# A change to a kernel

A Trainium2 kernel in raw Bass. Each change is traced through the code before it is run; then its result is given, and at the end why.

## The inputs

From the reference program:

~~~python
kernel_name = 'mk_gnn_preln_d4_gnn_r16_f4b2e1'
~~~

The reference program's inputs, by name, type and shape:

~~~text
x: float32 [6250, 128]
src: int32 [200000]
dst: int32 [200000]
edge_attr_16: float32 [200000, 16]
edge_type_8: int32 [200000]
L0_gnn_W_l: float32 [128, 128]
L0_gnn_b_l: float32 [128]
L0_gnn_W_r: float32 [128, 128]
L1_gnn_coeff: float32 [8, 2]
L1_gnn_W: float32 [3, 128, 128]
L1_gnn_h_bias: float32 [128]
L1_gnn_loop_weight: float32 [128, 128]
L2_gnn_Wq: float32 [128, 128]
L2_gnn_bq: float32 [128]
L2_gnn_Wk: float32 [128, 128]
L2_gnn_bk: float32 [128]
L2_gnn_Wv: float32 [128, 128]
L2_gnn_bv: float32 [128]
L2_gnn_We: float32 [16, 128]
L2_gnn_Wskip: float32 [128, 128]
L2_gnn_bskip: float32 [128]
L2_gnn_Wbeta: float32 [384, 1]
~~~

## The kernel

This version passes the check below. Parts that the changes do not touch are left out, as marked.

~~~python
import concourse.bass as bass
from concourse import mybir
from concourse.alu_op_type import AluOpType as ALU
from contextlib import ExitStack
F32 = mybir.dt.float32
I32 = mybir.dt.int32
U16 = mybir.dt.uint16
BF16 = mybir.dt.bfloat16
F16 = mybir.dt.float16
ACT = mybir.ActivationFunctionType
AX = mybir.AxisListType
ENGINE = mybir.EngineType
P = 128
N, D, E = 6250, 128, 200000
NB = -(-N // P)
NT = N - (NB - 1) * P
HEADS, HC, ED = 4, 32, 16
RELS, BASES = 8, 2
EP, EC = P, 1564
EH = EP // 2
C0, C1 = 1563, 1562
NBIN = NB + 1
G = 8
TILES = -(-(E // P + NB) // (2 * G)) * 2 * G
GROUPS = TILES // G
ITERS = GROUPS // 2
WD, CS = 4, 2 + ED
WS = CS + 1
QE = HEADS * ED
QW = D + QE + HEADS
CQ = EC // 4
K = 16
GC = 4
DEALS = EC // GC
GB = 4
RING = 4
TRASH = RING * P
CT = P // K
SPANS = -(-TILES // P)
CHUNKS = SPANS * CT
NOWHERE = DEALS * P
LIFT = 1 << 14
LOW = 64
BINS = 64
ATTR = 17
LB = 7
GAP = 256
CODE = 512
# ... lines 49 to 54 stand in the diff
    def __init__(self, eng, sem):
        self.eng, self.sem, self.n = eng, sem, 0
    def link(self, ins):
        ins.then_inc(self.sem, 1)
        self.n += 1
        self.eng.wait_ge(self.sem, self.n)
def wide(stat, rows=NB):
    return stat.unsqueeze(2).to_broadcast([P, rows, D])
def part_of(r):
    return slice(r * LB, (r + 1) * LB)
def norm_moments(nc, chain, moments, stat, src, r, var_ready):
    here = part_of(r)
    for b in range(r * LB, (r + 1) * LB):
        last = nc.vector.bn_stats(moments[:, b, :], src[:, b, :])
    chain.link(last)
    part = lambda n: moments[:, here, n:n + 1].rearrange("p b a -> p (b a)")
    nc.vector.tensor_tensor(stat[:, 0, here], part(1), part(4), ALU.add)
    nc.vector.tensor_tensor(stat[:, 1, here], part(1), part(4), ALU.subtract)
    chain.link(nc.vector.tensor_tensor(stat[:, 3, here], part(2), part(5), ALU.add))
    chain.link(nc.vector.scalar_tensor_tensor(stat[:, 2, here], stat[:, 1, here], D / 4.0, stat[:, 1, here], ALU.mult, ALU.mult))
    nc.vector.tensor_tensor(stat[:, 2, here], stat[:, 2, here], stat[:, 3, here], ALU.add).then_inc(var_ready, 1)
    chain.link(nc.vector.tensor_scalar(stat[:, 0, here], stat[:, 0, here], 0.5, None, ALU.mult))
def norm_centre(nc, dve, chain, stat, src, tmp, r, root_ready, centred):
    here = part_of(r)
    dve.wait_ge(root_ready, r + 1)
    chain.link(nc.vector.reciprocal(stat[:, 1, here], stat[:, 3, here]))
    for b in range(r * LB, (r + 1) * LB):
        last = nc.vector.tensor_scalar(tmp[:, b, :], src[:, b, :], stat[:, 0, b:b + 1], stat[:, 1, b:b + 1], ALU.subtract, ALU.mult)
    last.then_inc(centred, 1)
def norm_root(nc, act, stat, eps, r, var_ready, root_ready):
    act.wait_ge(var_ready, r + 1)
    nc.scalar.activation(stat[:, 3, part_of(r)], stat[:, 2, part_of(r)], ACT.Sqrt, bias=eps[:, 0:1], scale=1.0 / D).then_inc(root_ready, 1)
def norm_relu(nc, act, dst, tmp, r, centred, ready):
    act.wait_ge(centred, r + 1)
    nc.scalar.activation(dst[:, part_of(r), :], tmp[:, part_of(r), :], ACT.Relu).then_inc(ready, 1)
def norm_store(sp, table, h, ready, stored):
    rows = table.rearrange("(r b p) d -> r p b d", b=LB, p=P)
    for r in range(NB // LB):
        sp.wait_ge(ready, r + 1)
        sp.dma_start(rows[r], h[:, r * LB:(r + 1) * LB, :]).then_inc(stored, 16)
    sp.wait_ge(stored, 16 * (NB // LB))
def edge_halves(flat):
    return ((slice(0, EH), C0, flat[0:EH * C0].rearrange("(p c) -> p c", c=C0)),
            (slice(EH, EP), C1, flat[EH * C0:E].rearrange("(p c) -> p c", c=C1)))
def for_pads(write):
    write(slice(0, EP), slice(C0, EC))
    return write(slice(EH, EP), slice(C1, C0))
def blocks_of(nc, engine, table, first, count, below=NB):
    _, values = nc.values_load_multi_w_load_instructions(
        table[0:1, bass.ds(first, count)], engines=(engine,), min_val=0, max_val=below - 1,
        skip_runtime_bounds_check_because="the sort writes block numbers below NB, and tiles below TILES")
    return values
def build(nc, x_in, src_in, dst_in, ea_in, et_in, wl_in, bl_in, wr_in, coeff_in, w1_in, hb_in, loop_in,
          wq_in, bq_in, wk_in, bk_in, wv_in, bv_in, we_in, wskip_in, bskip_in, wbeta_in, out):
    h_tab = nc.dram_tensor("h_tab", (NB * P, D), F32).ap()
    kv_tab = nc.dram_tensor("kv_tab", (NB * P, 2 * D), F32).ap()
    dealt_dst = nc.dram_tensor("dealt_dst", (TRASH * K + TILES * P, WD), BF16).ap()
    staged = nc.dram_tensor("staged", (NOWHERE + P, K * WS), I32).ap()
    by_src = nc.dram_tensor("by_src", (TILES * P, WS), I32).ap()
    by_dst = dealt_dst[TRASH * K:, :]
    with ExitStack() as keep:
        first_done = keep.enter_context(nc.semaphore("first_done"))
        sent_dst, sent_src = ([keep.enter_context(nc.semaphore(f"sent_{name}{r}")) for r in range(RING)] for name in ("dst", "src"))
        def sb(name, shape, dt=F32, where=keep):
            return where.enter_context(nc.sbuf_tensor(name, list(shape), dt))
        def ranks_of(name, where):
            return (sb(f"chunk_{name}", [P, EC], F32, where), sb(f"slot_{name}", [P, EC], F32, where),
                    sb(f"first_{name}", [BINS, DEALS + 1], F32, where), sb(f"open_{name}", [BINS, DEALS], F32, where))
        x = sb("x", [P, NB, D])
        h = sb("h", [P, NB, D])
        tmp = sb("tmp", [P, NB, D])
        stat = sb("stat", [P, 4, NB])
        moments = sb("moments", [P, NB, 6])
        ident = sb("ident", [P, P])
        place = sb("place", [P, P])
        minus = sb("minus", [P, P])
        before = sb("before", [P, P], F16)
        blk_dst = sb("blk_dst", [1, TILES], I32)
        blk_src = sb("blk_src", [1, TILES], I32)
        ends_src = sb("ends_src", [1, NB], I32)
        code = sb("guard_code", [P, NB, 1])
        rep_row = sb("guard_row", [P, NB, 1], I32)
        rep = sb("guard_edge", [P, NB, WS], I32)
# ... lines 138 to 140 left out
        with ExitStack() as edges:
            ranks_src = ranks_of("src", edges)
            words_src = sb("words_src", [P, EC, 2], F32, edges)
            chunk_row = sb("chunk_row", [P, CHUNKS], I32, edges)
            with ExitStack() as others:
                ranks_dst = ranks_of("dst", others)
                words_dst = sb("words_dst", [P, EC, WD], BF16, others)
                shift = [sb(f"shift_{part}", [BINS, DEALS], BF16, others) for part in ("high", "low")]
                ends, rises = ([sb(f"{name}_{part}", [BINS, DEALS + 1], F16, others) for part in ("high", "low")] for name in ("ends", "rises"))
                owner = sb("owner", [BINS, TILES], F16, others)
                chunk_no = sb("chunk_no", [P, CHUNKS], F32, others)
                done_with = rank_phase(nc, x_in, src_in, dst_in, et_in, x, h, tmp, moments, stat, ident, place, minus, before, lane, blk_dst, blk_src,
                                       ends_src, eps, trash, ranks_dst, ranks_src, words_dst, words_src, h_tab, by_dst, staged, first_done,
                                       shift, ends, rises, owner, chunk_no)
                done_with = deal_phase(nc, ranks_dst, shift, words_dst, place, trash, dealt_dst, sent_dst, done_with,
                                       ends, rises, owner, chunk_no, chunk_row)
            with ExitStack() as sums0:
                acc = sb("acc0", [P, NB, D + 1], F32, sums0)
                w_raw, bias0 = sb("w_raw", [P, 2, D], F32, sums0), sb("bias0", [P, D], F32, sums0)
                done_with = sum_deal_phase(nc, acc, place, blk_dst, by_dst, h_tab, ranks_src, words_src, ea_in, tmp, staged, sent_src, done_with,
                               x, bias0, w_raw, wl_in, bl_in, wr_in)
                mean_phase(nc, acc, x, h, tmp, moments, stat, ident, eps, w_raw, h_tab, words_src, chunk_row, staged, by_src, done_with)
        with ExitStack() as sums1:
            acc = sb("acc1", [P, NB, 2 * D], F32, sums1)
            acc3 = acc[:].rearrange("p b c -> p (b c)")[:, 0:NB * D].rearrange("p (b c) -> p b c", c=D)
            of = Weights(nc, sums1)
            flat = tmp[:].rearrange("p b d -> p (b d)")
            scan = [flat[:, n * TILES:(n + 1) * TILES].unsqueeze(2) for n in range(3)]
            relation_phase(nc, acc, x, scan, place, minus, lane, ident, blk_dst, blk_src, by_dst, by_src, h_tab, coeff_in, of,
                           (w1_in, hb_in, loop_in, wq_in, bq_in, wk_in, bk_in, wv_in, bv_in, we_in, wskip_in, bskip_in, wbeta_in))
            with ExitStack() as heads:
                qtab = sb("qtab", [P, NB, QW], F32, heads)
                skip = tmp
                zs = sb("zs", [P, NB], F32, heads)
                project_phase(nc, acc, x, h, tmp, moments, stat, ident, eps, of, scan + [ends_src], code, kv_tab, qtab, skip, zs,
                              by_src, rep_row, rep)
                att = acc[:].rearrange("p b c -> p (b c)")[:, 0:NB * (D + HEADS)].rearrange(
                    "p (b c) -> p b c", c=D + HEADS)
                attend_phase(nc, acc, att, qtab, h, rep, x, skip, ident, place, blk_src, by_src, kv_tab, moments, stat)
                beta_phase(nc, att, skip, zs, x, h, qtab[:, :, 0:D], moments, stat, eps, of.wz[:], h_tab)
            sum_phase(nc, "l3", acc3, minus, blk_src, by_src, h_tab)
            final_phase(nc, acc3, x, ident, out)
def rank_phase(nc, x_in, src_in, dst_in, et_in, x, h, tmp, moments, stat, ident, place, minus, before, lane,
               blk_dst, blk_src, ends_src, eps, trash, ranks_dst, ranks_src, words_dst, words_src, h_tab, by_dst, staged, first_done,
               shift, ends, rises, owner, chunk_no):
    with ExitStack() as own:
        sb = lambda name, shape, dt=F32: own.enter_context(nc.sbuf_tensor(name, list(shape), dt))
        done_with = []
        def sem(name):
            done_with.append(own.enter_context(nc.semaphore(name)))
            return done_with[-1]
        chunk_dst, slot_dst, chunk_src, slot_src = ranks_dst[0], ranks_dst[1], ranks_src[0], ranks_src[1]
        src_i = sb("src_i", [P, EC], I32)
        dst_i, et_i = chunk_src[:].bitcast(I32), slot_src[:].bitcast(I32)
        bin_dst, bin_src = sb("bin_dst", [P, EC], BF16), sb("bin_src", [P, EC], BF16)
        after_zero = h[:].rearrange("p b d -> p (b d)")[:, TILES * WD // 2:]
        onehot = [sb(f"onehot{s}", [P, EC], F16)[:] for s in range(2)]
        onehot += [after_zero[:, t * EC // 2:(t + 1) * EC // 2].bitcast(F16) for t in range(BINS_AHEAD - 2)]
        room = tmp[:].rearrange("p b d -> p (b d)")
        cnt, run = room[0:BINS, 0:EC], room[0:BINS, EC:2 * EC]
        int_a, int_b = (room[:, k * EC:(k + 1) * EC].bitcast(I32) for k in (2, 3))
        start = sb("start", [BINS, EC], F16)
        last_row, last_lift, bin_no = sb("last_row", [BINS, P], F16), sb("last_lift", [BINS, P], F16), sb("bin_no", [BINS, 1])
        from_last = sb("from_last", [P, BINS], BF16)
        halves_of_a = room[0:BINS, 2 * EC:3 * EC].bitcast(F16)
        row_eq = halves_of_a[:, 0:EC]
        row_value, row_sel = room[0:BINS, 0:EC], room[0:BINS, 3 * EC:4 * EC].bitcast(F16)[:, 0:EC]
        bins = sb("bins", [P, BINS])
        twice = sb("twice", [P, 2 * BINS], F16)
        lower = sb("lower", [BINS, BINS])
        tcol = sb("tcol", [BINS, 4])
        tint = sb("tint", [BINS, 3], I32)
        upto = sb("upto", [BINS, DEALS + 1], I32)
        whole = sb("whole", [BINS, DEALS + 1])
        more = sb("more", [BINS, DEALS])
        back = sb("back", [BINS, DEALS])
        away = [sb(f"away{n}", [BINS, DEALS], I32) for n in range(3)]
        lane_bits = sb("lane_bits", [P, 2], I32)
        tile_no = sb("tile_no", [BINS, TILES], F16)
        lists = sb("lists", [BINS, DEALS + 1])
        stages = sb("stages", [BINS, DEALS + 1])
        rest = sb("rest", [BINS, 1])
        beyond = sb("beyond", [BINS, 1])
        line, rise = sb("line", [BINS, DEALS + 1]), sb("rise", [BINS, DEALS + 1], I32)
        high = sb("high", [BINS, DEALS + 1], I32)
        reached = sb("reached", [BINS, TILES], BF16)
        real = sb("real", [BINS, 1], BF16)
        zeros16 = sb("zeros16", [P, CQ], F16)
        first_idx, first_row = sb("first_idx", [P, 1], I32), sb("first_row", [P, D])
        banks = [own.enter_context(nc.psum_tensor(f"sort_ps{s}", [P, 4, 512], F32)) for s in range(2)]
        zero = h[:].rearrange("p b d -> p (b d)")[:, 0:TILES * WD // 2].bitcast(I32)
        x_loaded, idx_loaded, et_loaded, zeroed = sem("x_loaded"), sem("idx_loaded"), sem("et_loaded"), sem("zeroed")
        consts, built, zero_ready, x_padded = sem("consts"), sem("const_chain"), sem("zero_ready"), sem("x_padded")
        steps = sem("sort_steps")
        oh_ready = [sem(f"onehot_ready{s}") for s in range(2)]
        oh_used = [sem(f"onehot_used{s}") for s in range(2)]
        slot_used = [sem(f"slot_used{s}") for s in range(2)]
        mask_ready, mask_used, start_ready = sem("mask_ready"), sem("mask_used"), sem("start_ready")
        start_row_ready = [sem(f"start_row_ready{t}") for t in range(BINS_AHEAD)]
        row_bins_ready, row_sel_ready, row_found = sem("row_bins_ready"), sem("row_sel_ready"), sem("row_found")
        cnt_ready, tiles_ready, base_ready = sem("cnt_ready"), sem("tiles_ready"), sem("base_ready")
        more_ready, first_ready, firsts_read = sem("more_ready"), sem("first_ready"), sem("firsts_read")
        reached_ready, blk_ready, blk_used = sem("reached_ready"), sem("blk_ready"), sem("blk_used")
        var_ready, root_ready, h_ready, h_stored = sem("var0"), sem("root0"), sem("h0_ready"), sem("h0_stored")
        centred = sem("centred0")
        ZD, ZS = TILES * WD, K * WS
        ZEROS = 16 * 2
        SERVED = (-(-NB // 2), NB // 2)
        with nc.Block() as block:
            @block.sync
            def _(sp):
                for to, of, loaded in ((dst_i, dst_in, idx_loaded), (src_i[:], src_in, idx_loaded), (et_i, et_in, et_loaded)):
                    for rows_, n, flat in edge_halves(of):
                        sp.dma_start(to[rows_, 0:n], flat).then_inc(loaded, 16)
                sp.wait_ge(x_padded, 1)
                sp.dma_start(x[:, 0:NB - 1, :], x_in[0:(NB - 1) * P, :].rearrange("(b p) d -> p b d", p=P)).then_inc(x_loaded, 16)
                sp.dma_start(x[0:NT, NB - 1, :], x_in[(NB - 1) * P:N, :]).then_inc(x_loaded, 16)
                sp.wait_ge(zero_ready, 1)
                dst_flat = by_dst.rearrange("(p r) w -> p (r w)", p=P)
                sp.dma_start(dst_flat, zero.bitcast(BF16)[:, 0:ZD]).then_inc(zeroed, 16)
                sp.dma_start(staged[NOWHERE:, :], zero[:, 0:ZS]).then_inc(zeroed, 16)
                for turn in range(2):
                    sp.wait_ge(start_ready, turn + 1)
                    for b in range(NB):
                        t = b % BINS_AHEAD
                        if b >= BINS_AHEAD:
                            sp.wait_ge(mask_used, turn * NB + b - BINS_AHEAD + 1)
                        sp.dma_start(onehot[t][P - 1:P, :], start[b:b + 1, :]).then_inc(start_row_ready[t], 16)
                sp.wait_ge(zeroed, ZEROS)
                norm_store(sp, h_tab, h, h_ready, h_stored)
            @block.gpsimd
            def _(pool):
                ch = Chain(pool, built)
                def keep_where(ap, op, fill, base, pattern, mult=1):
                    ch.link(nc.gpsimd.affine_select(out=ap, in_=ap, compare_op=op, fill=fill, base=base,
                                                    pattern=pattern, channel_multiplier=mult))
                ch.link(nc.gpsimd.memset(ident[:], 0.0))
                keep_where(ident[:], ALU.not_equal, 1.0, 0, [[-1, P]])
                for table, size, base in ((place, P, 1), (minus, P, -1), (bins, BINS, 0), (tile_no, TILES, 0)):
                    ch.link(nc.gpsimd.iota(table[:], pattern=[[1 if base >= 0 else -1, size]], base=base, channel_multiplier=0,
                                           allow_small_or_imprecise_dtypes=True))
                ch.link(nc.gpsimd.iota(trash[:], pattern=[[P, RING]], base=0, channel_multiplier=1, allow_small_or_imprecise_dtypes=True))
                ch.link(nc.gpsimd.iota(lists[:], pattern=[[0, (DEALS + 1) // RING], [-P, RING]], base=TRASH, channel_multiplier=0,
                                       allow_small_or_imprecise_dtypes=True))
                ch.link(nc.gpsimd.iota(stages[:], pattern=[[P, DEALS + 1]], base=LIFT, channel_multiplier=0, allow_small_or_imprecise_dtypes=True))
                ch.link(nc.gpsimd.iota(chunk_no[:], pattern=[[P * CT, SPANS], [1, CT]], base=0, channel_multiplier=CT, allow_small_or_imprecise_dtypes=True))
                ch.link(nc.gpsimd.memset(rest[:], 0.0))
                keep_where(rest[:], ALU.not_equal, float(TILES), -NB, [[0, 1]])
                ch.link(nc.gpsimd.memset(before[:], 1.0))
                keep_where(before[:], ALU.is_gt, 0.0, 0, [[1, P]], -1)
                keep_where(before[:], ALU.not_equal, 1.0, 1 - P, [[0, P]])
                for table, value in ((last_row, 1.0), (last_lift, K - 1.0)):
                    ch.link(nc.gpsimd.memset(table[:], 0.0))
                    ch.link(nc.gpsimd.memset(table[0:NB, P - 1:P], value))
                ch.link(nc.gpsimd.memset(from_last[:], 0.0))
                keep_where(from_last[:], ALU.not_equal, 1.0, 1 - P, [[0, BINS]])
                ch.link(nc.gpsimd.iota(bin_no[:], pattern=[[0, 1]], base=0, channel_multiplier=1, allow_small_or_imprecise_dtypes=True))
                ch.link(nc.gpsimd.memset(lower[:], 1.0))
                keep_where(lower[:], ALU.is_gt, 0.0, 0, [[1, BINS]], -1)
                ch.link(nc.gpsimd.memset(twice[:], 0.0))
                ch.link(nc.gpsimd.memset(twice[:, BINS:BINS + 1], 1.0))
                ch.link(nc.gpsimd.memset(real[:], 1.0))
                keep_where(real[:], ALU.is_ge, 0.0, -1, [[0, 1]])
                keep_where(real[:], ALU.is_ge, 0.0, NB - 1, [[0, 1]], -1)
                ch.link(nc.gpsimd.memset(eps[:], LN_EPS))
                ch.link(nc.gpsimd.memset(lane_bits[:], 0))
                for half in range(2):
                    ch.link(nc.gpsimd.iota(lane_bits[64 * half:64 * half + 64, half:half + 1], pattern=[[0, 1]],
                                           base=63 << 23, channel_multiplier=1 << 24))
                nc.gpsimd.memset(zeros16[:], 0.0).then_inc(consts, 1)
# ... lines 311 to 316 stand in the diff
                    norm_root(nc, act, stat, eps, r, var_ready, root_ready)
                    if r:
                        norm_relu(nc, act, h, tmp, r - 1, centred, h_ready)
                norm_relu(nc, act, h, tmp, NB // LB - 1, centred, h_ready)
            @block.vector
            def _(dve):
                ch = Chain(dve, steps)
                nc.vector.memset(x[:, NB - 1, :], 0.0).then_inc(x_padded, 1)
                nc.vector.memset(zero, 0).then_inc(zero_ready, 1)
                for t in (dst_i, src_i, et_i):
                    ch.link(for_pads(lambda r, c: nc.vector.memset(t[r, c], 0)))
                dve.wait_ge(idx_loaded, 64)
                dve.wait_ge(consts, 1)
                nc.vector.tensor_copy(lane[:], lane_bits[:].bitcast(F32))
                def split(key, bin_out, place_out, sign):
                    ch.link(nc.vector.tensor_scalar(int_a, key, 7, None, ALU.logical_shift_right))
                    ch.link(nc.vector.tensor_scalar(int_b, key, P - 1, None, ALU.bitwise_and))
                    ch.link(nc.vector.tensor_copy(bin_out[:], int_a))
                    ch.link(nc.vector.tensor_scalar(place_out, int_b.unsqueeze(2), 1.0, sign, ALU.add, ALU.mult))
                def in_parts(of, parts):
                    ch.link(nc.vector.tensor_scalar(high[:], of[:], 6, 6, ALU.logical_shift_right, ALU.logical_shift_left))
                    ch.link(nc.vector.tensor_copy(parts[0][:], high[:]))
                    ch.link(nc.vector.tensor_scalar(high[:], of[:], LOW - 1, None, ALU.bitwise_and))
                    ch.link(nc.vector.tensor_copy(parts[1][:], high[:]))
                def find_chunks():
                    nc.vector.scalar_tensor_tensor(line[:, 0:DEALS], stages[:, 0:DEALS], tcol[:, 2:3], back[:], ALU.subtract, ALU.add)
                    ch.link(nc.vector.memset(line[:, DEALS:], float(NOWHERE + LIFT)))
                    nc.vector.tensor_copy(rise[:, 0:1], line[:, 0:1])
                    ch.link(nc.vector.tensor_tensor(rise[:, 1:], line[:, 1:], line[:, 0:DEALS], ALU.subtract))
                    in_parts(rise, rises)
                    ch.link(nc.vector.tensor_scalar(line[:], whole[:], tcol[:, 2:3], None, ALU.add))
                    nc.vector.tensor_copy(rise[:, 0:DEALS], line[:, 0:DEALS])
                    ch.link(nc.vector.tensor_tensor(rise[:, DEALS:], line[:, DEALS:], tcol[:, 3:4], ALU.add))
                    in_parts(rise, ends)
                    ch.link(nc.vector.tensor_scalar(beyond[:], tcol[:, 1:2], tcol[:, 0:1], rest[:, 0:1], ALU.add, ALU.add))
                    ch.link(nc.vector.scalar_tensor_tensor(owner[:], tile_no[:], beyond[:, 0:1], reached[:], ALU.is_lt, ALU.mult))
                def rank(turn, bins_of, ranks, blk):
                    chunk, slot, first, opened = ranks
                    ch.link(for_pads(lambda r, c: nc.vector.memset(bins_of[r, c], float(NB))))
                    for b in range(NB):
                        s, n = b % 2, b // 2
                        if turn or n:
                            dve.wait_ge(oh_used[s], turn * SERVED[s] + n)
                        nc.vector.tensor_scalar(onehot[s][:], bins_of[:], bins[:, b:b + 1], None, ALU.is_equal).then_inc(oh_ready[s], 1)
                    nc.vector.memset(int_b[0:BINS, :], 0)
                    dve.wait_ge(cnt_ready, turn + 1)
                    ch.link(nc.vector.tensor_copy(cnt.rearrange("p (c q) -> p c q", c=4), banks[0][0:BINS, :, 0:CQ]))
                    ch.link(nc.vector.tensor_tensor_scan(run, cnt, int_b[0:BINS, :].bitcast(F32), 0.0, ALU.add, ALU.add))
                    ch.link(nc.vector.tensor_scalar(tint[:, 0:1], run[:, EC - 1:EC], float(P - 1), None, ALU.add))
                    ch.link(nc.vector.tensor_scalar(tint[:, 1:2], tint[:, 0:1], 7, None, ALU.logical_shift_right))
                    nc.vector.tensor_copy(tcol[:, 0:1], tint[:, 1:2]).then_inc(tiles_ready, 1)
                    ch.link(nc.vector.tensor_tensor(cnt, run, cnt, ALU.subtract))
                    nc.vector.tensor_copy(upto[:, 0:DEALS].unsqueeze(2), cnt.rearrange("p (g c) -> p g c", c=GC)[:, :, 0:1])
                    ch.link(nc.vector.tensor_copy(upto[:, DEALS:], run[:, EC - 1:EC]))
                    ch.link(nc.vector.tensor_scalar(tint[:, 2:3], upto[:, DEALS:], K - 1, None, ALU.bitwise_and))
                    ch.link(nc.vector.tensor_scalar(upto[:], upto[:], 4, None, ALU.logical_shift_right))
                    ch.link(nc.vector.tensor_copy(whole[:], upto[:]))
                    nc.vector.scalar_tensor_tensor(more[:], whole[:, 1:], 1.0, whole[:, 0:DEALS], ALU.add, ALU.subtract).then_inc(more_ready, 1)
                    dve.wait_ge(base_ready, turn + 1)
                    ch.link(nc.vector.tensor_copy(tcol[:, 1:2], banks[1][0:BINS, 0, 0:1]))
                    nc.vector.tensor_scalar(reached[:], tile_no[:], tcol[:, 1:2], None, ALU.is_ge).then_inc(reached_ready, 1)
                    nc.vector.tensor_scalar(tcol[:, 2:3], tcol[:, 1:2], float(P // K), None, ALU.mult)
                    nc.vector.tensor_scalar(tcol[:, 3:4], tint[:, 2:3], 0.0, None, ALU.is_gt)
                    dve.wait_ge(first_ready, turn + 1)
                    filled = banks[1][0:BINS, 1, 0:DEALS]
                    ch.link(nc.vector.tensor_tensor(back[:], filled, whole[:, 0:DEALS], ALU.subtract))
                    of_group = back[:].unsqueeze(2).to_broadcast([BINS, DEALS, GC])
                    by_group = lambda table: table.rearrange("p (g c) -> p g c", c=GC)
                    ch.link(nc.vector.scalar_tensor_tensor(by_group(start[:]), of_group, float(K), by_group(cnt), ALU.mult, ALU.add))
                    nc.vector.scalar_tensor_tensor(by_group(row_value), of_group, float(K), by_group(run), ALU.mult, ALU.add).then_inc(start_ready, 1)
                    if turn:
                        find_chunks()
                    else:
                        ch.link(nc.vector.scalar_tensor_tensor(away[0][:], lists[:, 0:DEALS], tcol[:, 2:3], back[:], ALU.add, ALU.subtract))
                        ch.link(nc.vector.tensor_scalar(away[1][:], away[0][:], 7, 7, ALU.logical_shift_right, ALU.logical_shift_left))
                        ch.link(nc.vector.tensor_scalar(away[2][:], away[0][:], P - 1, None, ALU.bitwise_and))
                        for n in range(2):
                            nc.vector.tensor_copy(shift[n][:], away[n + 1][:])
                    nc.vector.memset(first[:, DEALS:], 0.0)
                    nc.vector.tensor_scalar(first[:, 0:DEALS], filled, 1.0, None, ALU.add)
# ... lines 397 to 508 left out
def sum_phase(nc, tag, acc, place, blk, sorted_edges, table):
# ... lines 510 to 512 left out
    with ExitStack() as own:
        sb = lambda name, shape, dt=F32: own.enter_context(nc.sbuf_tensor(f"{tag}_{name}", list(shape), dt))
        sem = lambda name: own.enter_context(nc.semaphore(f"{tag}_{name}"))
        words = [sb(f"words{b}", [P, T16, 3], I32) for b in range(3)]
# ... lines 517 to 525 left out
        with nc.Block() as block:
# ... lines 527 to 534 left out
            def _(pool):
                for q in range(QUADS):
# ... lines 537 to 543 left out
                    for j in range(H):
                        pool.indirect_dma_start(rows[b][:, j, :], None, table,
                                                bass.IndirectOffsetOnAxis(ap=words[k % 3][:, at + j, 0:1], axis=0)
                                                ).then_inc(rows_ready[b], 16)
            @block.vector
            def _(dve):
# ... lines 550 to 562 left out
                for q in range(QUADS):
# ... lines 564 to 566 left out
                    for j in range(H):
# ... lines 568 to 571 left out
                        a = acc[:, bass.ds(blocks[j], 1), :]
# ... lines 573 to 587 left out
class Dealer:
# ... lines 589 to 592 left out
        sb = lambda name, shape, dt=F32: own.enter_context(nc.sbuf_tensor(f"{tag}_{name}", list(shape), dt))
# ... lines 594 to 651 left out
        to = self.filled[b][:, 0:n, :].rearrange("p c (k w) -> p c k w", k=K)
# ... lines 653 to 695 left out
    def scalar(self, act, g):
# ... lines 697 to 706 left out
        if self.ints:
            nc.scalar.activation(self.out[r].bitcast(I32)[:, :, 0:1], dealt[:, :, 0:1], ACT.Copy)
# ... lines 709 to 711 left out
    def store(self, sp, g):
# ... lines 713 to 715 left out
        sp.dma_start(rows, self.out_pairs[pair][:, 0:count, :].bitcast(I32)).then_inc(self.sent[pair], 16)
# ... lines 717 to 723 left out
class Scatterer(Dealer):
    def __init__(self, nc, own, tag, ranks, shift, carried, dt, span, place, trash, table, sent):
# ... lines 726 to 735 left out
        self.rows = own.enter_context(nc.sbuf_tensor(f"{tag}_rows", [P, RING], I32))
        self.numbered = own.enter_context(nc.semaphore(f"{tag}_numbered"))
# ... lines 738 to 746 left out
        for to, of, n in ((self.chunk16, self.chunk, EC), (self.first16, self.first, DEALS + 1), (self.opened16, self.opened, DEALS)):
# ... lines 748 to 792 left out
    def gpsimd(self, pool, g):
# ... lines 794 to 796 left out
        pool.indirect_dma_start(self.table, bass.IndirectOffsetOnAxis(ap=self.rows[:, r:r + 1], axis=0),
# ... lines 798 to 803 left out
        sb = lambda name, shape: own.enter_context(nc.sbuf_tensor(f"chunks_{name}", list(shape), F32))
# ... lines 805 to 881 left out
def sum_deal_phase(nc, acc, place, blk, sorted_edges, table, ranks, words_src, ea_in, room, staged, sent, done_with,
# ... lines 883 to 886 left out
    with ExitStack() as own:
        sb = lambda name, shape, dt=F32: own.enter_context(nc.sbuf_tensor(f"l0_{name}", list(shape), dt))
# ... lines 889 to 897 left out
        index = [sb(f"index{b}", [P, T16, 1], I32) for b in range(WORDS)]
# ... lines 899 to 906 left out
        with nc.Block() as block:
# ... lines 908 to 939 left out
            def _(pool):
                for sem in done_with:
                    pool.sem_clear(sem)
                for q in range(QUADS):
# ... lines 944 to 949 left out
                    for j in range(H):
                        pool.indirect_dma_start(rows[b][:, j, 0:D], None, table,
                                                bass.IndirectOffsetOnAxis(ap=index[q // Q16 % WORDS][:, q % Q16 * H + j, :], axis=0)
# ... lines 953 to 958 left out
            def _(dve):
# ... lines 960 to 987 left out
                for q in range(QUADS):
# ... lines 989 to 995 left out
                    for j in range(H):
# ... lines 997 to 1000 left out
                        a = acc[:, bass.ds(blocks[j], 1), :]
# ... lines 1002 to 1023 left out
def mean_phase(nc, acc, x, h, tmp, moments, stat, ident, eps, w_raw, h_tab, room, chunk_row, staged, by_src, done_with):
    with ExitStack() as own:
        sb = lambda name, shape, dt=F32: own.enter_context(nc.sbuf_tensor(f"l0n_{name}", list(shape), dt))
# ... lines 1027 to 1035 left out
        R = NB // LB
        FETCH = 6
        flat = room[:].rearrange("p c w -> p (c w)").bitcast(I32)
# ... lines 1039 to 1041 left out
        with nc.Block() as block:
# ... lines 1043 to 1061 left out
            def _(pool):
                for k in range(CHUNKS):
# ... lines 1064 to 1066 left out
                    pool.indirect_dma_start(fetched[k % FETCH][0:n], None, staged, bass.IndirectOffsetOnAxis(ap=chunk_row[0:n, k:k + 1], axis=0)
# ... lines 1068 to 1142 left out
        sb = lambda name, shape: own.enter_context(nc.sbuf_tensor(f"w_{name}", list(shape), F32))
# ... lines 1144 to 1152 left out
        sb = lambda name, shape: own.enter_context(self.nc.sbuf_tensor(f"w_{name}", list(shape), F32))
# ... lines 1154 to 1209 left out
def relation_phase(nc, acc, x, scan, place, minus, lane, ident, blk_dst, blk_src, by_dst, by_src, h_tab, coeff_in, of, weights_in):
    H, AHEAD, WORDS = G // 2, 2, 4
    QUADS, T4 = TILES // H, RING * H
    with ExitStack() as own:
        sb = lambda name, shape, dt=F32: own.enter_context(nc.sbuf_tensor(f"l1_{name}", list(shape), dt))
        sem = lambda name: own.enter_context(nc.semaphore(f"l1_{name}"))
        words = [sb(f"words{b}", [P, T16, WD], BF16) for b in range(WORDS)]
        places = [sb(f"places{b}", [P, T16, 2], I32) for b in range(WORDS)]
        index = [sb(f"index{b}", [P, T16, 1], I32) for b in range(WORDS)]
# ... lines 1219 to 1226 left out
        power = sb("power", [P, T4, 2], I32)
# ... lines 1228 to 1246 left out
        decoded, links, kept, steps, numbered = sem("decoded"), sem("links"), sem("kept"), sem("steps"), sem("numbered")
# ... lines 1248 to 1251 left out
        with nc.Block() as block:
# ... lines 1253 to 1268 left out
            def _(pool):
                nc.gpsimd.iota(tile_no[:].rearrange("p t a -> p (t a)"), pattern=[[CODE, TILES]], base=0, channel_multiplier=0,
                               allow_small_or_imprecise_dtypes=True).then_inc(numbered, 1)
                for q in range(QUADS):
# ... lines 1273 to 1278 left out
                    for j in range(H):
                        pool.indirect_dma_start(rows[b][:, j, :], None, h_tab,
                                                bass.IndirectOffsetOnAxis(ap=index[q // Q16 % WORDS][:, q % Q16 * H + j, :], axis=0)).then_inc(rows_ready[b], 16)
# ... lines 1282 to 1296 left out
            def _(dve):
# ... lines 1298 to 1325 left out
                def add_up(q):
                    blocks = blocks_of(nc, ENGINE.DVE, blk_dst, q * H, H)
                    for j in range(H):
# ... lines 1329 to 1332 left out
                        a = acc[:, bass.ds(blocks[j], 1), :]
# ... lines 1334 to 1337 left out
                def keep_edges(r):
                    dve.wait_ge(picked, (r + 1) * RING)
                    nc.vector.tensor_scalar(power[:], pick[:, :, 0:2].bitcast(I32), 23, None, ALU.logical_shift_right).then_inc(decoded, 1)
# ... lines 1341 to 1406 left out
def guard_rows_of(nc, dve, ch, own, scan, code, rep_row, rows_ready):
    cont, codes, largest, ends_src = scan
    part = [own.enter_context(nc.sbuf_tensor(f"guard_part{n}", [P, NB, 1], I32)) for n in range(4)]
# ... lines 1410 to 1412 left out
    for first in range(0, NB, G):
        n = min(G, NB - first)
        ends = blocks_of(nc, ENGINE.DVE, ends_src, first, n, TILES)
        for j in range(n):
            last = nc.vector.tensor_copy(code[:, first + j:first + j + 1, :], largest[:, bass.ds(ends[j], 1), :])
    ch.link(last)
    whole, tile, mark_i, odd = part
# ... lines 1420 to 1430 left out
def project_phase(nc, acc, x, h, tmp, moments, stat, ident, eps, of, scan, code, kv_tab, qtab, skip, zs, dealt_src, rep_row, rep):
    QS, ZS = of.QS, of.ZS
    with ExitStack() as own:
        sb = lambda name, shape, dt=F32: own.enter_context(nc.sbuf_tensor(f"l2p_{name}", list(shape), dt))
# ... lines 1435 to 1446 left out
        R = NB // LB
        with nc.Block() as block:
# ... lines 1449 to 1456 left out
            def _(pool):
                pool.wait_ge(rows_ready, 1)
                pool.nop(nofuse=True)
                for b in range(NB):
                    pool.indirect_dma_start(rep[:, b, :], None, dealt_src, bass.IndirectOffsetOnAxis(ap=rep_row[:, b, :], axis=0)
# ... lines 1462 to 1560 left out
def attend_phase(nc, whole, acc, qtab, h, rep, x, skip, ident, place, blk, by_src, kv_tab, moments, stat):
# ... lines 1562 to 1564 left out
    with ExitStack() as own:
        sb = lambda name, shape, dt=F32: own.enter_context(nc.sbuf_tensor(f"l2_{name}", list(shape), dt))
# ... lines 1567 to 1569 left out
        own_words = sb("words", [P, 4, SIZE], I32)
        lent = (moments[:].rearrange("p b c -> p (b c)").bitcast(I32), stat[:].rearrange("p n b -> p (n b)").bitcast(I32))
# ... lines 1572 to 1608 left out
        with nc.Block() as block:
# ... lines 1610 to 1617 left out
            def _(pool):
                for b in range(NB):
                    pool.indirect_dma_start(whole[:, b, :], None, kv_tab, bass.IndirectOffsetOnAxis(ap=rep[:, b, 0:1], axis=0)
                                            ).then_inc(guard_rows, 16)
                for m in range(HALVES):
# ... lines 1623 to 1627 left out
                    for e in range(Q):
                        pool.indirect_dma_start(kv[s][:, q * Q + e, :], None, kv_tab,
                                                bass.IndirectOffsetOnAxis(ap=words[m % AHEAD][:, e, 0:1], axis=0)).then_inc(kv_ready[m % 4], 16)
# ... lines 1631 to 1661 left out
            def _(dve):
# ... lines 1663 to 1674 left out
                def add(i, n, e, blocks):
# ... lines 1676 to 1678 left out
                    a = acc[:, bass.ds(blocks[e], 1), :]
# ... lines 1680 to 1716 left out
            def _(pe):
# ... lines 1718 to 1728 left out
                def step(i, n):
# ... lines 1730 to 1732 left out
                    for e in range(Q):
                        last = nc.tensor.matmul(ps_q[q][:, e, 0:QW], turned[q][:, e, :],
                                                qtab[:, bass.ds(blocks[e], 1), :].rearrange("p a c -> p (a c)"), start=True, stop=True)
# ... lines 1736 to 1746 left out
        sb = lambda name, shape, dt=F32: own.enter_context(nc.sbuf_tensor(f"l2b_{name}", list(shape), dt))
# ... lines 1748 to 1752 left out
        R = NB // LB
# ... lines 1754 to 1813 left out
    R = NB // LB
# ... lines 1815 to 1860 left out
~~~

## The check

Each version is built for the chip and then run in the instruction-level simulator with its race detector on. The run must end, and the outputs must be finite and agree with the reference within bounds. A version can fail by a data race, a semaphore race, a deadlock, NaN or inf, wrong values, a read of memory that it has not written, or a refusal by the build. The simulator fills memory that was never written with NaN and refuses most reads of bytes that still belong to an earlier tile.

## Change 1, to the kernel above

~~~diff
--- before.py
+++ after.py
@@ -49,6 +49,7 @@
 T16 = 16
 LN_EPS = 1e-5
 BINS_AHEAD = 4
+WARM = ((128, D), (127, D), (126, D), (125, D), (124, D), (120, D), (119, D), (112, D), (64, D), (62, D), (16, D), (4, D), (2, D))
 BLOCKS = -(-DEALS // GB)
 PADDED = BLOCKS * GB + 4
 class Chain:
@@ -311,6 +312,12 @@
                 ch.link(nc.gpsimd.memset(first_idx[:], 0))
                 pool.indirect_dma_start(first_row[:], None, x_in, bass.IndirectOffsetOnAxis(ap=first_idx[:], axis=0)).then_inc(first_done, 16)
                 pool.wait_ge(first_done, 16)
+                warmed = 16
+                for n, _w in WARM:
+                    for _ in range(3):
+                        pool.indirect_dma_start(first_row[0:n, :], None, x_in, bass.IndirectOffsetOnAxis(ap=first_idx[0:n, :], axis=0)).then_inc(first_done, 16)
+                        warmed += 16
+                    pool.wait_ge(first_done, warmed)
             @block.scalar
             def _(act):
                 for r in range(NB // LB):
~~~

### Trace

1. The diff, hunk by hunk.
- Hunk 1 adds the constant `WARM`, 13 pairs (n, D); no buffer or semaphore is touched.
- Hunk 2 adds, at the end of the gpsimd stream of `rank_phase`, 13 groups of three `indirect_dma_start` gathers from `x_in` into `first_row[0:n, :]`, indexed by `first_idx[0:n, :]`. Each increments `first_done` by 16, and one `pool.wait_ge(first_done, warmed)` follows each group.

2. Names and space. `D` is 128 and is defined above `WARM`. `_w` is never used. The inner `for _ in range(3)` rebinds `_` as a local of the function `_(pool)`, and nothing in that body calls `_`. No tensor is allocated, so the SBUF and PSUM totals stay as they are.

3. The index operand. Is `first_idx[0:n, :]` written before the first gather reads it? `ch.link(nc.gpsimd.memset(first_idx[:], 0))` writes all 128 partitions, and `link` increments `built` and waits on it at once. Every index is 0, so each partition fetches row 0 of `x_in`, inside its N = 6250 rows. `x_in` is an input and holds data from the start.

4. Operand legality. `first_row` is [128, 128] fp32 in SBUF and `first_idx` is [128, 1] int32. The slices start at partition 0 and cover n = 128, 127, 126, 125, 124, 120, 119, 112, 64, 62, 16, 4, 2 partitions, all within the tile. Each row is 128 × 4 = 512 contiguous bytes, source and destination share a dtype, and the issuing queue is GpSimd, where indirect DMAs belong. No PSUM operand appears. The repeated index is on the source side, and a source may repeat. The Trainium skill does not say whether an indirect gather has a lowest partition count, so the n = 2 trip carries a small open risk of refusal; it is the last trip of the loop.

5. The semaphore, run by hand. The old gather brings `first_done` to 16, and `pool.wait_ge(first_done, 16)` stands before the new code.
- Trip 1, n = 128: three gathers, `warmed` goes 32, 48, 64, wait for 64.
- Trip 2, n = 127: 80, 96, 112, wait for 112.
- Trip 7, n = 119: wait for 16 + 7 × 48 = 352.
- Trip 13, n = 2: wait for 16 + 13 × 48 = 640.

Can a wait be met by different increments? Each threshold equals the sum of every increment issued so far, and the next group is issued only after the wait. The Trainium skill, "DMA: Bandwidth & Descriptors", warns of shared semaphores where the wait is for a partial count, and states that on the software path all 16 engines post their increment whatever the transfer shape. Thus 127 or 2 partitions still yield 16, every threshold is reachable, and each means all issued gathers have landed. Other users of `first_done` are not among the printed lines apart from its allocation and its passing to `rank_phase`.

6. Order between groups. Can gather 1 of trip 1 overlap the old gather into `first_row[:]`? `pool.wait_ge(first_done, 16)` is on the issuing engine and closes that. The last gather of trip k against the first of trip k + 1 is closed by `pool.wait_ge(first_done, warmed)`.

7. Order inside a group. Trip 1 issues three gathers back to back, and `warmed += 16` is only Python arithmetic between them. All three write `first_row[0:128, :]`, the same 512 bytes in each of 128 partitions. Does anything make gather 2 start after gather 1 has finished writing? The only wait is indented at the level of the outer loop, after all three. The same skill page states that descriptors on one queue start in order but are pipelined, that a later one may finish its write before an earlier one, and that sharing a queue is no substitute for waiting on the completion semaphore. Gathers 1, 2 and 3 are therefore three writes to the same SBUF bytes with no order between them. All carry row 0 of `x_in`, so the final bytes are equal in any order, but the accesses are unordered all the same. The pattern repeats in all 13 trips.

8. Remaining places. No printed line reads `first_row`, so no value in `out` depends on it. `consts` is incremented by the `zeros16` memset before the new code, so the vector stream is not held up. The new waits depend only on the GpSimd queue's own DMAs, which leaves no cycle for a deadlock.

9. Weighing. The write-after-write overlap on `first_row` is present on every schedule and is met at the second gather of trip 1. A refusal of a small gather is only possible and has no printed line behind it. Semaphore counts, indices and values close cleanly. The remaining doubt is whether the detector treats identical writes from one queue as ordered. The forecast is a data race on `first_row`.

Verdict before the run: it fails with a data race (chance of passing: 17 in 100).

### Result

The version failed with a data race.

~~~text
RaceCondition: Single-core race (core 0)
WRITE(first_row) without proper synchronization with prior op WRITE(first_row) that updates first_done to 32, but this WRITE only waited on first_done >= 16. Both are SDMA packets (numbered per (queue, engine) ring, over the whole run, in the order their producers registered them): prior is packets on SWDGE queue 0 (qPoolDynamic) engines 0,1,2,3,4,5,6,7,8,9,10,11,12,13,14,15 (#1 on engine 0); current is packets on SWDGE queue 0 (qPoolDynamic) engines 0,1,2,3,4,5,6,7,8,9,10,11,12,13,14,15 (#2 on engine 0): same ring (engine 0), but no packet from #1 up to (not including) #2 carries DMB or WB, a [cut]
Prior Instruction I-355 :  PL DMACopy out=[dt.float32@first_row_set:[[128, 128], [1, 128]]] in=[dt.float32@in_x_set:[[128, 6250], [1, 128]], dt.int32@first_idx_set:[[1, 128], [1, 1]], R[Pool_last_index_353]] queue=qPoolDynamic mode=Copy oob_is_err=True cce_op=AluOpType.bypass single_packet=False ant_dge_precooked=False  update:S[first_done]+=16
Current Instruction I-358 :  PL DMACopy out=[dt.float32@first_row_set:[[128, 128], [1, 128]]] in=[dt.float32@in_x_set:[[128, 6250], [1, 128]], dt.int32@first_idx_set:[[1, 128], [1, 1]], R[Pool_last_index_356]] queue=qPoolDynamic mode=Copy oob_is_err=True cce_op=AluOpType.bypass single_packet=False ant_dge_precooked=False  update:S[first_done]+=16
~~~

## Trying a fix

Step 7 found it. I-355 is gather 1 of trip 1, raising `first_done` to 32; I-358 is gather 2, covered only by the wait for 16. The message is cut after the barrier remark. Each gather needs its own full-count wait; separate destinations would cost SBUF.

~~~diff
--- before.py
+++ after.py
@@ -318,5 +318,5 @@
                         pool.indirect_dma_start(first_row[0:n, :], None, x_in, bass.IndirectOffsetOnAxis(ap=first_idx[0:n, :], axis=0)).then_inc(first_done, 16)
                         warmed += 16
-                    pool.wait_ge(first_done, warmed)
+                        pool.wait_ge(first_done, warmed)
             @block.scalar
             def _(act):
~~~

All 39 gathers stay, and each is now waited for at 32, 48, up to 640 before the next writes `first_row`. Every threshold equals all increments issued so far, so none can be met early or missed. No space is added. The open risk is a second fault behind the first: a refusal or a data complaint for an odd partition count such as 127, or a left-out user of `first_done`. That risk looks small. Chance of passing: 90 in 100.

The patched version passed the check.

The run confirms that a full-count wait after each gather clears the race, and that counts such as 127 and 2 build and simulate; the patched version was not run on a chip. The patch cures the fault and keeps all 39 gathers. It gives up the overlap of three gathers inside each group; since all of a group write the same rows, none of the new waits is surplus. No other printed place needs mending.

## Why change 1 failed

The rule is that sharing a ring, with no barrier packet between them, does not order two writes; a wait for the first's full count before the second does. It comes from the message and from the Trainium skill, "DMA: Bandwidth & Descriptors". Before the change, the single gather had no second writer among the printed lines.

On a chip (not run) the writes are unordered too, but all carry row 0 of `x_in` and no printed line reads `first_row`.

The trace in hindsight. Step 7 decided it, at the second gather of trip 1. The thresholds 64, 112, 352 and 640 recount correctly.

The doubt of step 9 is settled: the detector does not treat identical writes from one queue as ordered. The doubt of step 4 is settled for the build and simulator, since the patched version keeps the n = 2 gathers. Step 5 limited its claim about other users of `first_done` to printed lines. Step 8 went further: its conclusion that no value in `out` depends on `first_row` is not shown, because lines 397 to 508, where `rank_phase` goes on, are left out.

To carry over. When a change issues several DMAs back to back with one wait after the group, check that their destinations are disjoint and that none reads what an earlier one writes. Sharing a queue and carrying identical data does not order the writes; a wait for the full count of the completion semaphore between them does.
